# Keeping the feature rows resident in SBUF across both layers of a two-layer graph-attention kernel, with two mask buffers and relocated second-layer scratch

A Trainium2 kernel in raw Bass, reviewed for correctness before it was run.

## The reference

~~~python
import numpy as np
import jax
import jax.numpy as jnp
def _softmax(x, axis=-1):
    return jax.nn.softmax(x, axis=axis)
def _gelu(x):
    return jax.nn.gelu(x, approximate=True)
def _silu(x):
    return jax.nn.silu(x)
def _sigmoid(x):
    return jax.nn.sigmoid(x)
def _layernorm(x, axis=-1, eps=1e-05):
    m = jnp.mean(x, axis=axis, keepdims=True)
    v = jnp.var(x, axis=axis, keepdims=True)
    return (x - m) / jnp.sqrt(v + eps)
def _scatter_add(tgt, idx, src, axis=0):
    return tgt.at[idx].add(src)
def _segment_sum(src, seg, n):
    return jax.ops.segment_sum(src, seg, n)
kernel_name = 'mk_adj_preln_d2_adj_r2_c309c0'
def setup_inputs(seed: int=0):
    np.random.seed(seed)
    _w = jnp.asarray
    def _rec_inputs():
        import jax
        import jax.numpy as jnp
        _gk = jax.random.key(seed)
        x = -0.000929 + 1 * jax.random.normal(jax.random.fold_in(_gk, 1), (8192, 128), jnp.float32)
        _a = jax.random.bernoulli(jax.random.fold_in(_gk, 2), 0.000976562, (8192, 8192))
        adj = _a.astype(jnp.int32)
        return (x, adj)
    x, adj = _rec_inputs()
    def _L0_gnn_setup():
        import jax, jax.numpy as jnp
        import numpy as np
        N = 4096
        IN_F = 128
        N_HID = 64
        OUT_F = 128
        NEG = -9000000000000000.0
        def _xavier(key, shape, gain=1.414):
            fan_in, fan_out = shape
            a = gain * np.sqrt(6.0 / (fan_in + fan_out))
            return jax.random.uniform(key, shape, jnp.float32, -a, a)
        key = jax.random.key(seed)
        k_h, k_adj, k_ws, k_wt, k_wc = jax.random.split(key, 5)
        h = jax.random.normal(k_h, (N, IN_F), dtype=jnp.float32)
        adj = jax.random.randint(k_adj, (N, N), 0, 2, dtype=jnp.int32)
        Ws = _xavier(k_ws, (IN_F, N_HID))
        Wt = _xavier(k_wt, (IN_F, N_HID))
        Wc = _xavier(k_wc, (IN_F, OUT_F))
        return {'h': h, 'adj': adj, 'Ws': Ws, 'Wt': Wt, 'Wc': Wc}
    _L0_gnn_all = _L0_gnn_setup()
    _L0_gnn_in = {k: v for k, v in _L0_gnn_all.items() if k in ('Ws', 'Wt', 'Wc')}
    del _L0_gnn_all
    def _L1_gnn_setup():
        import jax, jax.numpy as jnp
        import numpy as np
        N = 4096
        IN_F = 128
        OUT_F = 128
        ALPHA = 0.2
        NEG_INF = -9000000000000000.0
        key = jax.random.key(seed)
        k1, k2, k3, k4 = jax.random.split(key, 4)
        h = jax.random.normal(k1, (N, IN_F), dtype=jnp.float32)
        adj = jax.random.randint(k2, (N, N), 0, 2, dtype=jnp.int32)
        W = jax.random.normal(k3, (IN_F, OUT_F), dtype=jnp.float32) * (1.0 / np.sqrt(IN_F))
        limit = 1.414 * np.sqrt(6.0 / (2 * OUT_F + 1))
        a = jax.random.uniform(k4, (2 * OUT_F, 1), dtype=jnp.float32, minval=-limit, maxval=limit)
        return {'h': h, 'adj': adj, 'W': W, 'a': a}
    _L1_gnn_all = _L1_gnn_setup()
    _L1_gnn_in = {k: v for k, v in _L1_gnn_all.items() if k in ('W', 'a')}
    del _L1_gnn_all
    return {'x': x, 'adj': adj, 'L0_gnn_Ws': _L0_gnn_in['Ws'], 'L0_gnn_Wt': _L0_gnn_in['Wt'], 'L0_gnn_Wc': _L0_gnn_in['Wc'], 'L1_gnn_W': _L1_gnn_in['W'], 'L1_gnn_a': _L1_gnn_in['a']}
def reference(x, adj, L0_gnn_Ws, L0_gnn_Wt, L0_gnn_Wc, L1_gnn_W, L1_gnn_a):
    import jax
    import jax.numpy as jnp
    def _L0_gnn_ref(h, adj, Ws, Wt, Wc):
        import jax, jax.numpy as jnp
        import numpy as np
        N = 4096
        IN_F = 128
        N_HID = 64
        OUT_F = 128
        NEG = -9000000000000000.0
        def _xavier(key, shape, gain=1.414):
            fan_in, fan_out = shape
            a = gain * np.sqrt(6.0 / (fan_in + fan_out))
            return jax.random.uniform(key, shape, jnp.float32, -a, a)
        Whs = h @ Ws
        Wht = h @ Wt
        e = jnp.einsum('nh,mh->nm', Whs, Wht)
        z = jnp.where(adj > 0, e, jnp.asarray(NEG, e.dtype))
        alpha = jax.nn.softmax(z, axis=-1)
        Whc = h @ Wc
        h_prime = alpha @ Whc
        return h_prime
    def _L1_gnn_ref(h, adj, W, a):
        import jax, jax.numpy as jnp
        import numpy as np
        N = 4096
        IN_F = 128
        OUT_F = 128
        ALPHA = 0.2
        NEG_INF = -9000000000000000.0
        Wh = h @ W
        a1 = a[:OUT_F, 0]
        a2 = a[OUT_F:, 0]
        s1 = Wh @ a1
        s2 = Wh @ a2
        e = jax.nn.leaky_relu(s1[:, None] + s2[None, :], negative_slope=ALPHA)
        masked = jnp.where(adj > 0, e, NEG_INF)
        attention = jax.nn.softmax(masked, axis=1)
        h_prime = attention @ Wh
        return jax.nn.elu(h_prime)
    h = jnp.maximum(_layernorm(x, axis=-1), 0.0)
    x = x + _L0_gnn_ref(h, adj, L0_gnn_Ws, L0_gnn_Wt, L0_gnn_Wc)
    h = jnp.maximum(_layernorm(x, axis=-1), 0.0)
    x = x + _L1_gnn_ref(h, adj, L1_gnn_W, L1_gnn_a)
    return x
_drawn_inputs = setup_inputs
def setup_inputs(seed=0):
    import zlib
    import numpy as np
    out = dict(_drawn_inputs(seed))
    spreads = {}
    factors = {}
    for name, (base, spread) in spreads.items():
        noise = np.random.default_rng([zlib.crc32(name.encode()), seed]).standard_normal(out[name].shape)
        drawn = base * np.exp(spread * noise) if base else spread * noise
        out[name] = jnp.asarray(drawn.astype(out[name].dtype))
    for name, factor in factors.items():
        out[name] = (out[name] * factor).astype(out[name].dtype)
    return out
~~~

## The kernel before

This version passed the check below.

Parts that the change does not touch are left out, as marked.

~~~python
import math
from contextlib import ExitStack
import numpy as np
import concourse.bass as bass
from concourse import mybir
F32 = mybir.dt.float32
F16 = mybir.dt.float16
BF16 = mybir.dt.bfloat16
F8 = mybir.dt.float8e4
I32 = mybir.dt.int32
U32 = mybir.dt.uint32
ALU = mybir.AluOpType
ACT = mybir.ActivationFunctionType
AX_X = mybir.AxisListType.X
P = 128
D = 128
NHID = 64
STEPS = 8
LAG = 10
PRE = 16.0
SCORE = PRE * PRE
OFF = float(2 ** 53)
LOWEST = -3.0e38
FLOOR = -float(2 ** 40)
SLOPE = 0.2
SHIFT = 50.0
UNIT = 2.0 ** -90
NONE = 2.0 ** 84
DEPTH = 30.0
EPS = 1e-5
S2_LIMIT = 4.5
S1_LIMIT = 40.0
W_LIMIT = 4.0
BD = 32.0
VW = D + 1
MASK_LEAD = 2
SLOT = 32
QB = P // SLOT
XW = D + 4
BENT = (6, 7)
TOP_LIMIT = float(2 ** 50)
def gnn_kernel(nc, x, xB, adj, adjB, Ws, Wt, Wc, W1, a1, out, x_mid, sel, sel_pick):
    N = x.shape[0]
    TILES = N // P
    CW = N // STEPS
    MW = 2 * CW
    MCH = N // MW
    GW = 4 * P
    GROUPS = N // GW
    NB = TILES
    SB = NB // QB
    QCH = NB // 4
    assert CW == 2 * GW and TILES == 64 and D == P
    with ExitStack() as ctx:
        def sb(name, shape, dt):
            return ctx.enter_context(nc.sbuf_tensor(name, shape, dt))
        def pb(name, shape, dt):
            return ctx.enter_context(nc.psum_tensor(name, shape, dt))
        def sem(name):
            return ctx.enter_context(nc.semaphore(name))
        arena = sb("arena", [P, 6 * N], F32)
        def part(start, words, dt=F32):
            view = arena[:, start:start + words]
            return view if dt == F32 else view.bitcast(dt)
        ADJ, VALS, KP, QQ, MASK, CC, POSX, VS, PT, K2, MS, END, TOP = (
            0, 8192, 16384, 20480, 28672, 32768, 34816, 36864, 40992, 43040, 44064, 45088, 46080)
        y_rows = part(ADJ, N).rearrange("p (t d) -> p t d", d=D)
        c_vals = part(VALS, 8192, F16).rearrange("p (b v) -> p b v", v=2 * D)
        kp = part(KP, 4096, F16).rearrange("p (b k) -> p b k", k=2 * NHID)
        cq_hi = part(QQ, 4096, F16)
        cq_lo = part(QQ + 4096, 4096, F16)
        MASK_AT = (MASK, MASK + 2048, ADJ + 4096, ADJ + 6144)
        mask_8 = [part(at, 2048, F8).rearrange("p (b n) -> p b n", n=P) for at in MASK_AT]
        mask_u = [part(at, 2048, U32).rearrange("p (b w) -> p b w", w=P // 4) for at in MASK_AT]
        pick = part(CC, 1024, F8).rearrange("p (u b s) -> p u b s", u=2, s=SLOT)
        pick_w = part(CC, 1024, F16).rearrange("p (u n) -> p u n", u=2)
        posx = part(POSX, NB // 2, F16)
        pos_top = part(POSX + NB // 2, NB // 2, F16)
        v_sel = part(VS, 2 * SB * VW).rearrange("p (r s v) -> p r s v", r=2, v=VW)
        p_T = part(PT, 2048)
        k_sel = part(K2, 1024, F16)
# ... lines 82 to 92 left out
        off_i = part(TOP + 2752, P // 2, BF16)
        ones_b = part(TOP + 2816, P // 2, BF16)
        slot_i = part(TOP + 2880, SLOT, I32)
        slots = part(TOP + 2912, SLOT // 2, F16)
        ind = part(TOP + 2992, NB // 2, F16)
        wv = part(VALS, NB * XW, F16).rearrange("p (b l v) -> p b l v", l=2, v=XW)
        assert NB * XW <= QQ - VALS
        r_row = part(QQ, N)
        bdv = part(MASK, 2 * 4 * XW).rearrange("p (r i v) -> p r i v", r=2, v=XW)
        ca_rep = part(MASK + 8 * XW, 2 * P).rearrange("p (k n) -> p k n", k=2)
        x1_sel = part(VS, 2 * SB * XW).rearrange("p (r s v) -> p r s v", r=2, v=XW)
        W1A = VS + 2 * SB * XW
        w_raw = [part(at, 2048).rearrange("p (s n) -> p s n", n=P) for at in (W1A, 5120)]
        w_msk = part(W1A + 2048, 4096).rearrange("p (r s n) -> p r s n", r=2, n=P)
        assert W1A + 6144 <= TOP + 2304 and 5120 + 2048 <= VALS
        m_in = part(MASK + 2048, 1024, F16).rearrange("p (r n) -> p r n", r=2)
        m_in8 = part(MASK + 2048, 1024, F8).rearrange("p (r s n) -> p r s n", r=2, n=P)
        tot = part(0, STEPS * VW).rearrange("p (n v) -> p n v", v=VW)
        x8 = part(2048, STEPS * D).rearrange("p (n d) -> p n d", d=D)
        y8 = part(3072, STEPS * D).rearrange("p (n d) -> p n d", d=D)
        e8 = part(4096, STEPS * D).rearrange("p (n d) -> p n d", d=D)
        z = part(0, 2 * N).rearrange("p (b n) -> p b n", b=2)
        adj_sb = part(2 * N, N, I32).rearrange("p (j n) -> p j n", j=MCH)
        off_sb = part(3 * N, N // 4, BF16).rearrange("p (b n) -> p b n", b=4)
        vals = part(3 * N + N // 4, N, F16).rearrange("p (t v) -> p t v", v=2 * D)
        QK = 4 * N + N // 4
        qk = part(QK, 3 * N // 2, F16).rearrange("p (k n) -> p k n", k=3)
        q_hi, q_lo, k_hl = qk[:, 0, :], qk[:, 1, :], qk[:, 2, :]
        s_row = part(QK, N)
        p_hi = part(5 * N + 3 * N // 4, N // 8, F16).rearrange("p (r n) -> p r n", r=4)
        p_lo = part(5 * N + 7 * N // 8, N // 8, F16).rearrange("p (r n) -> p r n", r=4)
        ga_rep = part(QK + N, 2 * P).rearrange("p (k n) -> p k n", k=2)
        x_all = [part(at, N).rearrange("p (t d) -> p t d", d=D) for at in (VS, ADJ, N, N)]
        X_LOADS = (1, None, 2, 3)
        h_sb = [part(at, 2 * GW).rearrange("p (b n) -> p b n", b=2) for at in (TOP, TOP, 0, 0)]
        hT_sb = [part(at + 2 * GW, 2 * GW).rearrange("p (b n) -> p b n", b=2) for at in (TOP, TOP, 0, 0)]
        a_reps = [None, ca_rep, None, ga_rep]
        x_midB = x_mid.rearrange("(p t) d -> p t d", p=P)
        SPANS = [((0, 16), (16, 32), (32, 64)), ((0, 48), (48, 64)), ((0, TILES),), ((0, TILES),)]
        BEFORE = [0, 3, 5, 6]
        EARLY = 2
        PREFIX_AT = (11, 15)
        x_t = sb("x_t", [P, 2, D], F32)
        y_t = sb("y_t", [P, 2, D], F32)
        u_t = sb("u_t", [P, 4, D], F32)
        ident = sb("ident", [P, P], F32)
        w_sb = sb("w_sb", [P, 3, P], F32)
# ... lines 140 to 174 left out
        KV = NHID + D
# ... lines 176 to 222 left out
        mean_ready = sem("mean_ready")
        rows_ready = sem("rows_ready")
        parts_made = sem("parts_made")
        decided = sem("decided")
        compared = sem("compared")
        differ_ready = sem("differ_ready")
        differ_ps = sem("differ_ps")
        decided_redo = sem("decided_redo")
        adj_in = [[sem(f"adj_in{b}_{c}") for c in range(4)] for b in range(2)]
        adj_early = [[sem(f"adj_early{b}_{c}") for c in range(4)] for b in range(2)]
        evac_settled = sem("evac_settled")
        ind_max = sem("ind_max")
        ind_ready = sem("ind_ready")
        pre_ready = sem("pre_ready")
        posx_ready = sem("posx_ready")
        pick_ready = sem("pick_ready")
        pos_kept = sem("pos_kept")
        pick_out = [sem(f"pick_out{b}") for b in range(2)]
        kg_done = sem("kg_done")
        k_evac = sem("k_evac")
        vg_done = sem("vg_done")
        v_evac = sem("v_evac")
        mg_done = sem("mg_done")
# ... lines 246 to 248 left out
        part_max = sem("part_max")
        mx_ready = sem("mx_ready")
        mx_turned = sem("mx_turned")
        top_done = sem("top_done")
        max_done = sem("max_done")
        p_done = sem("p_done")
        pv_done = sem("pv_done")
        inv_done = sem("inv_done")
        y_ready = sem("y_ready")
        x_in = [sem(f"x_in{b}") for b in range(2)]
        y_out = [sem(f"y_out{b}") for b in range(2)]
        m_ld = [sem(f"m_ld{b}") for b in range(2)]
        pick_ld = [sem(f"pick_ld{b}") for b in range(2)]
        xg_done = sem("xg_done")
        xg_evac = sem("xg_evac")
        w_made = sem("w_made")
        bend_done = sem("bend_done")
        act_settled = sem("act_settled")
        w_act = sem("w_act")
        w_ready = sem("w_ready")
        xv_done = sem("xv_done")
        tot_in = sem("tot_in")
        fin0_done = sem("fin0_done")
        fin1_done = sem("fin1_done")
        h8_ready = sem("h8_ready")
        h8_exp = sem("h8_exp")
        x8_in = sem("x8_in")
        elu_part = sem("elu_part")
        y8_ready = sem("y8_ready")
        y8_out = sem("y8_out")
        g_adj_in = [sem(f"g_adj_in{j}") for j in range(MCH)]
        mask_act = sem("mask_act")
        mask_pool = sem("mask_pool")
        g_sc_ready = sem("g_sc_ready")
        masked = sem("masked")
        max_ready = sem("max_ready")
# ... lines 285 to 298 left out
        PREP = TILES // 4
        HALF = STEPS // 2
        BATCHES = [(j, 0, STEPS) for j in range(STEPS - 1)] + [(STEPS - 1, 0, HALF), (STEPS - 1, HALF, STEPS)]
        NGRP = 4
        def wait(eng, s, value):
            if not (isinstance(value, int) and value <= 0):
                eng.wait_ge(s, value)
        def within(t, lo, hi):
            return not isinstance(t, int) or lo <= t < hi
        def tile_sweep(eng, step, fetched=True):
# ... lines 309 to 356 left out
        def _(sp):
            def load_rows(src, mode, quarters=range(4)):
                n = TILES // 4
                for q in quarters:
                    rows = slice(q * n, (q + 1) * n)
                    sp.dma_start(x_all[mode][:, rows, :], src[:, rows, :]).then_inc(xall_in[q], 16)
            def load_weights():
                sp.dma_start(w_sb[:, 0, 0:NHID], Ws).then_inc(w_in, 16)
                sp.dma_start(w_sb[:, 0, NHID:2 * NHID], Ws).then_inc(w_in, 16)
                sp.dma_start(w_sb[:, 1, 0:NHID], Wt).then_inc(w_in, 16)
                sp.dma_start(w_sb[:, 1, NHID:2 * NHID], Wt).then_inc(w_in, 16)
                sp.dma_start(w_sb[:, 2, :], Wc).then_inc(w_in, 16)
                with nc.allow_non_contiguous_dma(reason="256 numbers"):
                    sp.dma_start(a_sb[:, :], a1.rearrange("(k d) o -> d (k o)", k=2)).then_inc(w_in, 16)
            def load_x(t, b):
                sp.dma_start(x_t[:, b, :], x[bass.ts(t, P), :]).then_inc(x_in[b], 16)
            def store_y(t, b):
                sp.wait_ge(y_ready, t + 1)
                sp.dma_start(x_midB[:, bass.ds(t, 1), :].rearrange("p o d -> p (o d)"),
                             y_rows[:, bass.ds(t, 1), :].rearrange("p o d -> p (o d)")).then_inc(y_out[b], 16)
            def store_mask(t, b):
                sp.wait_ge(m_evac, t * 4 + 4)
                sp.dma_start(sel[bass.ds(t, 1), :, :].rearrange("o p n -> p (o n)"),
                             m_sel[:, b, :, :].rearrange("p s w -> p (s w)")).then_inc(m_out[b], 16)
            def store_pick(t, b):
                sp.wait_ge(pick_ready, t + 1)
                sp.dma_start(sel_pick[bass.ds(t, 1), :, :].rearrange("o p n -> p (o n)"), pick_w[:, b, :]
                             ).then_inc(pick_out[b], 16)
            def tile_io(i, b):
                if there(i, 1):
                    store_pick(i - 1, 1 - b)
                if there(i, 2):
                    store_mask(i - 2, b)
                if there(i, 4):
                    store_y(i - 4, b)
                if within(i, 4, TILES + 2):
                    load_x(i - 2, b)
                if isinstance(i, int) and i == 4:
                    sp.wait_ge(mean_ready, 1)
                    sp.dma_start(w_sb[:, 0, :], W1).then_inc(w_in, 16)
            load_rows(xB, 0, (0,))
            load_weights()
            load_rows(xB, 0, (1, 2, 3))
            load_x(0, 0)
            load_x(1, 1)
            tile_sweep(sp, tile_io, fetched=False)
            sp.wait_ge(y_out[0], 16 * (TILES // 2))
            sp.wait_ge(y_out[1], 16 * (TILES // 2))
            sp.wait_ge(m_out[0], 16 * (TILES // 2))
            sp.wait_ge(m_out[1], 16 * (TILES // 2))
            sp.wait_ge(pick_out[0], 16 * (TILES // 2))
            sp.wait_ge(pick_out[1], 16 * (TILES // 2))
            def load_selection(t, b):
                wait(sp, xg_done, t * 6 - 6)
                sp.dma_start(pick_w[:, b, :], sel_pick[bass.ds(t, 1), :, :].rearrange("o p n -> p (o n)")
                             ).then_inc(pick_ld[b], 16)
                wait(sp, w_ready, t * 2 - 2)
                sp.dma_start(m_in[:, b, :], sel[bass.ds(t, 1), :, :].rearrange("o p n -> p (o n)")
                             ).then_inc(m_ld[b], 16)
            for t in range(2):
                load_selection(t, t)
            def selected_keys():
                def batch_io(j, u):
                    if j or u >= 2:
                        load_selection(j * STEPS + u, u % 2)
                    if u == 6:
                        wait(sp, y8_ready, j)
                        sp.dma_start(x8[:, :, :], x_midB[:, bass.ts(j, STEPS), :]).then_inc(x8_in, 16)
                        if not isinstance(j, int) or j:
                            sp.dma_start(out[bass.ts(j - 1, CW), :].rearrange("(n p) d -> p n d", p=P), y8[:, :, :]
                                         ).then_inc(y8_out, 16)
                def last_store():
                    for k in range(2):
                        at = slice(k * HALF, k * HALF + HALF)
                        rows = slice((STEPS - 1) * CW + k * HALF * P, (STEPS - 1) * CW + (k + 1) * HALF * P)
                        sp.wait_ge(y8_ready, STEPS + k)
                        sp.dma_start(out[rows, :].rearrange("(n p) d -> p n d", p=P), y8[:, at, :]
                                     ).then_inc(y8_out, 16)
                    sp.wait_ge(y8_out, 16 * (STEPS + 1))
                batch_sweep(batch_io, last_store)
            def layer_io(layer):
                base = layer * TILES
                src, dst = (x, x_mid) if layer == 0 else (x_mid, out)
                def row_io(t, b, load_adj=True, load_x=True, store=True):
                    tau = t + base
                    if load_adj:
                        for j in range(MCH):
                            wait(sp, mask_act, tau * MCH + (j + 1 - MCH))
                            wait(sp, mask_pool, tau * MCH + (j + 1 - MCH))
                            sp.dma_start(adj_sb[:, j, :],
                                         adj[bass.ts(t, P), j * MW:(j + 1) * MW]).then_inc(g_adj_in[j], 16)
                    wait(sp, g_y_ready, tau - 2)
                    if load_x:
                        sp.dma_start(x_t[:, 1 - b, :], src[bass.ts(t - 1, P), :]).then_inc(g_x_in[1 - b], 16)
                    if store:
                        sp.dma_start(dst[bass.ts(t - 3, P), :], y_t[:, 1 - b, :]).then_inc(g_y_out[1 - b], 16)
                row_io(0, 0, load_x=False, store=False)
                row_io(1, 1, store=False)
# ... lines 455 to 474 left out
        def _(pool):
            nc.gpsimd.memset(ident[:, :], 0.0).then_inc(ident0, 1)
            pool.wait_ge(ident0, 1)
            nc.gpsimd.affine_select(out=ident[:, :], in_=ident[:, :], compare_op=ALU.not_equal, fill=1.0,
                                    base=0, pattern=[[-1, P]], channel_multiplier=1).then_inc(ident_ready, 1)
            nc.gpsimd.memset(tri_f[:, :], 1.0).then_inc(tri0, 1)
            pool.wait_ge(tri0, 1)
            nc.gpsimd.affine_select(out=tri_f[:, :], in_=tri_f[:, :], compare_op=ALU.is_ge, fill=0.0,
                                    base=0, pattern=[[1, P]], channel_multiplier=-1).then_inc(const_pool, 1)
# ... lines 484 to 486 left out
            def make_h(G, b, mode):
                tiles = range(G * NGRP + 2, G * NGRP + NGRP)
                for k, (lo, hi) in enumerate(SPANS[mode]):
                    if lo <= tiles[0] < hi:
                        pool.wait_ge(rstd_ready, BEFORE[mode] + k + 1)
                if mode == 0:
                    pool.wait_ge(xall_in[G // 4], 16)
                else:
                    pool.wait_ge(y_ready, (G + 1) * NGRP)
                wait(pool, hT_ps_ready, mode * PREP + G - 1)
                for i, tile in enumerate(tiles):
                    last = nc.gpsimd.tensor_scalar(h_sb[mode][:, b, (2 + i) * P:(3 + i) * P], x_all[mode][:, tile, :],
                                                   rstd[:, 2, tile:tile + 1], rstd[:, 3, tile:tile + 1],
                                                   ALU.mult, ALU.add)
                last.then_inc(h_pool, 1)
            def load_chunk(t, c):
                if t >= 4:
                    last = t - 2 if t >= 6 else t - 4
                    pool.wait_ge(mg_done, last * 4 + (c + 1))
                landed = adj_early if 2 <= t < 4 else adj_in
                pool.dma_start(mask_8[t if t < 4 else t % 2][:, c * QCH:(c + 1) * QCH, :], adjB[t, c, :, :, :]
                               ).then_inc(landed[t % 2][c], 16)
            pool.wait_ge(xall_in[3], 16)
            for c in range(4):
                load_chunk(0, c)
            for G in range(PREP):
                make_h(G, G % 2, 0)
                if G < 12:
                    load_chunk(1 + G // 4, G % 4)
            for t in range(4, TILES):
                for c in range(4):
                    load_chunk(t, c)
            for G in range(PREP):
                make_h(G, G % 2, 1)
            def mask(tau, m):
                pool.wait_ge(g_adj_in[m // 2], 16 * (tau + 1))
                wait(pool, masked, tau * STEPS + (m - 3))
                pool.sem_inc(pool_settled, 1)
                nc.gpsimd.tensor_scalar(off_sb[:, m % 4, :], adj_sb[:, m // 2, CW:2 * CW], 0.0, OFF,
                                        ALU.is_le, ALU.mult).then_inc(mask_pool, 1)
            def masks(layer):
# ... lines 528 to 537 left out
        def _(pe):
# ... lines 539 to 584 left out
            def prepare(mode):
# ... lines 586 to 590 left out
                for b in range(2):
                    if mode == 1 and b == 1:
                        pe.wait_ge(y_ready, TILES)
                    project(b, b, base, mode)
                    transpose_h(b + 2, b, mode)
# ... lines 596 to 618 left out
            def pick_values(t, b, g):
                wait(pe, v_evac, t * 4 + g)
                settle()
                for s in range(4):
                    for l in range(2):
                        for j in range(QB):
                            k = (g * 4 + s) * QB + j
                            last = nc.tensor.matmul(vg_ps[j * SLOT:(j + 1) * SLOT, s * D:(s + 1) * D],
                                                    pick[:, b, k, :], c_vals[:, k, l * D:(l + 1) * D],
                                                    start=(l == 0), stop=(l == 1), skip_group_check=True)
                last.then_inc(vg_done, 1)
            def pick_mask(t, b, q):
                if q == 0:
                    pe.wait_ge(pick_ready, t + 1)
                wait(pe, m_evac, t * 4 + q)
                settle()
                mask = mask_8[t if isinstance(t, int) and t < 4 else b]
                for s in range(4):
                    for j in range(QB):
                        k = (q * 4 + s) * QB + j
                        last = nc.tensor.matmul(mg_ps[j * SLOT:(j + 1) * SLOT, s * P:(s + 1) * P],
                                                pick[:, b, k, :], mask[:, k, :],
                                                start=True, stop=True, skip_group_check=True)
                last.then_inc(mg_done, 1)
            def scores(t, b, q):
                pe.wait_ge(k_evac, t * 4 + (q + 1))
# ... lines 645 to 657 left out
            def turn_maximum(t):
                pe.wait_ge(mx_ready, t + 1)
                wait(pe, y_ready, t - 1)
                nc.tensor.transpose(mx_ps, mx_b[:, :], ident[:, :]).then_inc(mx_turned, 1)
            def weigh(t, b, g):
                pe.wait_ge(p_done, t * 2 + (g // 2 + 1))
                pe.wait_ge(v_evac, t * 4 + (g + 1))
                if g == 0:
                    wait(pe, y_ready, t)
                    pe.wait_ge(top_done, min(t + 2, TILES) if isinstance(t, int) else t + 2)
                    nc.tensor.matmul(pv_ps, ones_b[:, :], mean_rows[0], start=True, stop=False, skip_group_check=True)
                for k in range(4):
# ... lines 670 to 839 left out
        def _(act):
# ... lines 841 to 859 left out
            def copy_hT(G, b, base):
# ... lines 861 to 863 left out
                nc.scalar.activation(hT_sb[mode][:, b, :], tr_ps[:, b, :] if mode else ctr_ps[b], ACT.Relu,
                                     accum_out=h_sums[:, mode, bass.ds(G, 1)]).then_inc(hT_ready, 1)
            def high_parts(G, b, base, mode):
                act.wait_ge(proj_ready, G + base + 1)
# ... lines 868 to 887 left out
            def rows(G, mode):
# ... lines 889 to 893 left out
                else:
                    act.wait_ge(y_ready, (G + 1) * NGRP)
                make_h(G, G % 2, mode)
            def second_preparation():
# ... lines 898 to 958 left out
            def take_values(t, b, g):
                act.wait_ge(vg_done, t * 4 + (g + 1))
                wait(act, pv_done, t * 4 + (g - 7))
                nc.scalar.activation(v_sel[:, b, 4 * g:4 * g + 4, 0:D],
                                     vg_ps.rearrange("p (s v) -> p s v", v=D), ACT.Copy).then_inc(v_evac, 1)
            def take_mask(t, b, q):
                act.wait_ge(mg_done, t * 4 + (q + 1))
                if q == 0:
                    wait(act, m_out[b], (t - b) * 8)
# ... lines 968 to 1004 left out
            def take_rows(t, b, g):
                act.wait_ge(xg_done, t * 6 + (g + 1))
                n = min(3, SB - 3 * g)
                nc.scalar.activation(x1_sel[:, b, 3 * g:3 * g + n, :].rearrange("p s v -> p (s v)"),
                                     xg_ps[g % 3][:, 0:n * XW], ACT.Copy).then_inc(xg_evac, 1)
            for g in range(6):
                take_rows(0, 0, g)
            def bend(t, b, h):
# ... lines 1013 to 1026 left out
                last.then_inc(w_act, 1)
            def take_sum(t, b, u, batch):
                act.wait_ge(xv_done, t * 2 + 2)
                if u == 0:
                    wait(act, h8_ready, batch)
                nc.scalar.activation(tot[:, u, :], xv_ps[b], ACT.Copy).then_inc(tot_in, 1)
            def exp_h(j):
                at = slice(*BATCHES[j][1:])
                act.wait_ge(h8_ready, j + 1)
                nc.scalar.activation(e8[:, at, :], y8[:, at, :], ACT.Exp).then_inc(h8_exp, 1)
            def selected_keys():
                def step(j, u):
# ... lines 1039 to 1054 left out
                batch_sweep(step, last)
            def mask(tau, m):
                act.wait_ge(g_adj_in[m // 2], 16 * (tau + 1))
                wait(act, masked, tau * STEPS + (m - 3))
# ... lines 1059 to 1116 left out
        def _(dve):
# ... lines 1118 to 1131 left out
            def row_moments(mode, tile):
                nc.vector.bn_stats(stat[:, tile, :], x_all[mode][:, tile, :]).then_inc(moments, 1)
            def all_moments(mode, q):
                quarter = TILES // 4
# ... lines 1136 to 1143 left out
            def variances(mode, k):
                lo, hi = SPANS[mode][k]
                at = slice(lo, hi)
                dve.wait_ge(moments, TILES * mode + hi)
                link(nc.vector.tensor_tensor(rstd[:, 0, at], stat[:, at, 1], stat[:, at, 4], ALU.subtract))
                nc.vector.tensor_tensor(mean2[:, at], stat[:, at, 1], stat[:, at, 4], ALU.add)
# ... lines 1150 to 1152 left out
                link(nc.vector.scalar_tensor_tensor(rstd[:, 1, at], rstd[:, 1, at], 1.0 / D, rstd[:, 2, at],
                                                    ALU.mult, ALU.add))
                nc.vector.tensor_scalar(rstd[:, 1, at], rstd[:, 1, at], EPS, None, ALU.add).then_inc(var_ready, 1)
            def scales(mode, k):
                at = slice(*SPANS[mode][k])
# ... lines 1158 to 1227 left out
                    if more:
                        copy_hT(G + 2, b, mode)
                for b in range(2):
                    group(b, b, True)
                group_sweep(dve, mode, lambda G, b: group(G, b, True))
                group(PREP - 2, 0, False)
                group(PREP - 1, 1, False)
            def indicate(t, b, h):
                for c in (2 * h, 2 * h + 1):
                    if isinstance(t, int) and t < 4:
                        dve.wait_ge((adj_in if t < 2 else adj_early)[b][c], 16)
                    else:
                        dve.wait_ge(adj_in[b][c], (t - b) * 8)
                at = slice(2 * h * QCH, (2 * h + 2) * QCH)
                mask = mask_u[t if isinstance(t, int) and t < 4 else b]
                nc.vector.reduce_max(ind_raw[:, at], mask[:, at, :], AX_X).then_inc(ind_max, 1)
                if h == 1:
                    dve.wait_ge(ind_max, t * 2 + 2)
                    nc.vector.tensor_scalar(ind[:, :], ind_raw, 0.0, None, ALU.is_gt).then_inc(ind_ready, 1)
            def place(t, src):
                dve.wait_ge(pre_ready, t + 1)
                dve.wait_ge(ind_ready, t + 1)
                wait(dve, pos_kept, t)
                nc.vector.tensor_tensor(posx, src, ind, ALU.mult).then_inc(posx_ready, 1)
            def make_pick(t, b):
                dve.wait_ge(posx_ready, t + 1)
                wait(dve, vg_done, t * 4 - 4)
                wait(dve, pick_out[b], (t - b) * 8)
                settle()
# ... lines 1257 to 1260 left out
                wait(dve, pos_kept, t)
                nc.vector.tensor_tensor(pos_top, pos_top, posx, ALU.max).then_inc(pos_kept, 1)
            def part_maximum(t, h):
                dve.wait_ge(sc_done, t * 4 + (2 * h + 2))
# ... lines 1265 to 1271 left out
            def maximum(t):
                dve.wait_ge(mx_turned, t + 1)
                nc.vector.reduce_max(row_max[:, bass.ds(t, 1)], mx_ps, AX_X).then_inc(top_done, 1)
                dve.wait_ge(top_done, t + 1)
                wait(dve, p_done, t * 2)
                nc.vector.tensor_scalar(neg_max[:, 0:1], row_max[:, bass.ds(t, 1)], -1.0 / SCORE, SHIFT, ALU.mult, ALU.add
                                        ).then_inc(max_done, 1)
            def denominator(t):
                dve.wait_ge(pv_done, t * 4 + 4)
                settle()
                nc.vector.reciprocal(invs[:, bass.ds(t, 1)], pv_ps[:, D:VW]).then_inc(inv_done, 1)
            def finish(t, b):
                dve.wait_ge(inv_done, t + 1)
                dve.wait_ge(x_in[b], (t - b) * 8 + 16)
                own = y_rows[:, bass.ds(t, 1), :].rearrange("p o d -> p (o d)")
                nc.vector.scalar_tensor_tensor(own, pv_ps[:, 0:D], invs[:, bass.ds(t, 1)], x_t[:, b, :],
                                               ALU.mult, ALU.add).then_inc(y_ready, 1)
                dve.wait_ge(y_ready, t + 1)
                nc.vector.bn_stats(stat[:, bass.ds(t, 1), :].rearrange("p o f -> p (o f)"), own
                                   ).then_inc(moments, 1)
            def tile_step(i, b):
                e, a, c, d = i - 1, i - 2, i - 3, i - 4
                if isinstance(i, int) and i < EARLY:
                    return
                if there(i, 3):
# ... lines 1297 to 1307 left out
                if isinstance(i, int) and i == TILES + 2:
                    dve.wait_ge(mg_done, TILES * 4)
                    turn_weights(0, mg_ps)
                    variances(1, 0)
# ... lines 1312 to 1377 left out
            def mean_parts(rows, left, done):
# ... lines 1379 to 1386 left out
                nc.vector.memset(rows[64:96, D:VW], 0.0)
                nc.vector.memset(rows[0:32, D:VW], UNIT).then_inc(rows_ready, 1)
            def turn_weights(k, src):
                dve.wait_ge(w_in, 96 + 112 * k)
# ... lines 1391 to 1462 left out
            def finish_a(j):
                batch, lo, hi = BATCHES[j]
                at = slice(lo, hi)
                dve.wait_ge(tot_in, batch * STEPS + hi)
                nc.vector.tensor_scalar(no_edge[:, 1, batch * STEPS + lo:batch * STEPS + hi], tot[:, at, D],
                                        1.0 / NONE, None, ALU.is_le).then_inc(fin0_done, 1)
                wait(dve, h8_ready, j)
                nc.vector.reciprocal(fin[:, 2, at], tot[:, at, D]).then_inc(fin1_done, 1)
                wait(dve, y8_out, batch * 16)
                dve.wait_ge(fin1_done, j + 1)
                nc.vector.tensor_tensor(y8[:, at, :], tot[:, at, 0:D],
                                        fin[:, 2, at].unsqueeze(2).to_broadcast([P, hi - lo, D]),
                                        ALU.mult).then_inc(h8_ready, 1)
            def above_zero(j):
                batch, lo, hi = BATCHES[j]
                at = slice(lo, hi)
                dve.wait_ge(h8_ready, j + 1)
                dve.wait_ge(x8_in, batch * 16 + 16)
                nc.vector.scalar_tensor_tensor(x8[:, at, :], y8[:, at, :], 0.0, x8[:, at, :], ALU.max, ALU.add
                                               ).then_inc(elu_part, 1)
            def below_zero(j):
                at = slice(*BATCHES[j][1:])
                dve.wait_ge(h8_exp, j + 1)
                nc.vector.tensor_scalar(e8[:, at, :], e8[:, at, :], 1.0, -1.0, ALU.min, ALU.add).then_inc(elu_part, 1)
            def finish_b(j):
                at = slice(*BATCHES[j][1:])
                dve.wait_ge(elu_part, j * 2 + 2)
                nc.vector.tensor_tensor(y8[:, at, :], x8[:, at, :], e8[:, at, :], ALU.add).then_inc(y8_ready, 1)
            def selected_keys():
                mean_parts(mean_rows[1], mean_v[:, 1, :], chain_rows)
                def step(j, u):
                    weights(j * STEPS + u, u % 2)
                    if not isinstance(j, int) or j:
                        if u == 0:
                            finish_a(j - 1)
                        if u == 2:
                            above_zero(j - 1)
# ... lines 1500 to 1509 left out
                def last():
# ... lines 1511 to 1514 left out
                    finish_b(STEPS)
                    dve.wait_ge(y8_ready, STEPS + 1)
                    dve.wait_ge(differ_ps, 1)
                    nc.vector.tensor_scalar(redo[:, :], ps[:, 6, 0:1], 0.0, None, ALU.is_gt
                                            ).then_inc(decided_redo, 1)
                batch_sweep(step, last)
            def layer_steps(layer):
# ... lines 1522 to 1541 left out
                def row_finish(t, b):
# ... lines 1543 to 1549 left out
                    if layer == 0:
# ... lines 1551 to 1554 left out
                        nc.vector.scalar_tensor_tensor(y_t[:, b, :], hi, inv[:, 1:2], u_t[:, 0, :],
                                                       ALU.mult, ALU.add).then_inc(g_y_ready, 1)
                    else:
                        chained(t, off + 2, nc.vector.tensor_scalar(u_t[:, 0, :], lo, inv[:, 1:2], None, ALU.mult))
# ... lines 1559 to 1561 left out
                def elu(t, b):
# ... lines 1563 to 1570 left out
                    nc.vector.scalar_tensor_tensor(y_t[:, b, :], u_t[:, 3, :], -1.0, u_t[:, 0, :],
                                                   ALU.add, ALU.add).then_inc(g_y_ready, 1)
                def step(t, b, c):
                    tau = t + base
# ... lines 1575 to 1579 left out
                    for i in range(2):
# ... lines 1581 to 1587 left out
                        if i == 0 and within(t, 0, TILES):
# ... lines 1589 to 1595 left out
                            else:
# ... lines 1597 to 1600 left out
                                nc.vector.scalar_tensor_tensor(given, s_row[:, at], s1_cur[:, b, 0:1], given,
                                                               ALU.add, ALU.max).then_inc(leaky_done, 1)
                                dve.wait_ge(leaky_done, t * STEPS + (c + 1))
                            settle()
# ... lines 1605 to 1645 left out
_INS = ["x", "xB", "adj", "adjB", "L0_gnn_Ws", "L0_gnn_Wt", "L0_gnn_Wc", "L1_gnn_W", "L1_gnn_a"]
# ... lines 1647 to 1649 left out
def kernel(**inputs):
# ... lines 1651 to 1656 left out
    for name in _INS:
# ... lines 1658 to 1665 left out
        args.append(nc.dram_tensor(f"in_{name}", a.shape, _mybir.dt.from_np(a.dtype), kind="ExternalInput").ap())
    shape = inputs["x"].shape
    out = nc.dram_tensor("out_x", shape, _mybir.dt.float32, kind="ExternalOutput").ap()
    x_mid = nc.dram_tensor("x_mid", shape, _mybir.dt.float32, kind="Internal").ap()
    sel = nc.dram_tensor("sel", (shape[0] // P, P, 1024), _mybir.dt.float16, kind="Internal").ap()
    sel_pick = nc.dram_tensor("sel_pick", (shape[0] // P, P, 1024), _mybir.dt.float16, kind="Internal").ap()
# ... lines 1672 to 1675 left out
~~~

## The change

The rows of x are loaded once into the area that later holds the first layer's output. The first layer adds its result onto them in place, and the second layer takes its residual from the same rows. This removes the per-tile reload of x, the store of the middle rows to DRAM and their reload per batch. To make room, the mask prefetch shrinks from four buffers to two, and the second layer's scratch (`tot`, `y8`, `e8`, `w_raw[1]`) moves to areas that the first layer has finished with.

~~~diff
--- before.py
+++ after.py
@@ -68,9 +68,9 @@
         c_vals = part(VALS, 8192, F16).rearrange("p (b v) -> p b v", v=2 * D)
         kp = part(KP, 4096, F16).rearrange("p (b k) -> p b k", k=2 * NHID)
         cq_hi = part(QQ, 4096, F16)
         cq_lo = part(QQ + 4096, 4096, F16)
-        MASK_AT = (MASK, MASK + 2048, ADJ + 4096, ADJ + 6144)
+        MASK_AT = (MASK, MASK + 2048)
         mask_8 = [part(at, 2048, F8).rearrange("p (b n) -> p b n", n=P) for at in MASK_AT]
         mask_u = [part(at, 2048, U32).rearrange("p (b w) -> p b w", w=P // 4) for at in MASK_AT]
         pick = part(CC, 1024, F8).rearrange("p (u b s) -> p u b s", u=2, s=SLOT)
         pick_w = part(CC, 1024, F16).rearrange("p (u n) -> p u n", u=2)
@@ -101,17 +101,17 @@
         bdv = part(MASK, 2 * 4 * XW).rearrange("p (r i v) -> p r i v", r=2, v=XW)
         ca_rep = part(MASK + 8 * XW, 2 * P).rearrange("p (k n) -> p k n", k=2)
         x1_sel = part(VS, 2 * SB * XW).rearrange("p (r s v) -> p r s v", r=2, v=XW)
         W1A = VS + 2 * SB * XW
-        w_raw = [part(at, 2048).rearrange("p (s n) -> p s n", n=P) for at in (W1A, 5120)]
+        w_raw = [part(at, 2048).rearrange("p (s n) -> p s n", n=P) for at in (W1A, VALS + NB * XW)]
         w_msk = part(W1A + 2048, 4096).rearrange("p (r s n) -> p r s n", r=2, n=P)
-        assert W1A + 6144 <= TOP + 2304 and 5120 + 2048 <= VALS
+        E8 = VALS + NB * XW + 2048
+        assert W1A + 6144 <= TOP + 2304 and E8 + STEPS * D <= QQ
         m_in = part(MASK + 2048, 1024, F16).rearrange("p (r n) -> p r n", r=2)
         m_in8 = part(MASK + 2048, 1024, F8).rearrange("p (r s n) -> p r s n", r=2, n=P)
-        tot = part(0, STEPS * VW).rearrange("p (n v) -> p n v", v=VW)
-        x8 = part(2048, STEPS * D).rearrange("p (n d) -> p n d", d=D)
-        y8 = part(3072, STEPS * D).rearrange("p (n d) -> p n d", d=D)
-        e8 = part(4096, STEPS * D).rearrange("p (n d) -> p n d", d=D)
+        tot = part(POSX + NB, STEPS * VW).rearrange("p (n v) -> p n v", v=VW)
+        y8 = part(CC + 1024, STEPS * D).rearrange("p (n d) -> p n d", d=D)
+        e8 = part(E8, STEPS * D).rearrange("p (n d) -> p n d", d=D)
         z = part(0, 2 * N).rearrange("p (b n) -> p b n", b=2)
         adj_sb = part(2 * N, N, I32).rearrange("p (j n) -> p j n", j=MCH)
         off_sb = part(3 * N, N // 4, BF16).rearrange("p (b n) -> p b n", b=4)
         vals = part(3 * N + N // 4, N, F16).rearrange("p (t v) -> p t v", v=2 * D)
@@ -121,14 +121,13 @@
         s_row = part(QK, N)
         p_hi = part(5 * N + 3 * N // 4, N // 8, F16).rearrange("p (r n) -> p r n", r=4)
         p_lo = part(5 * N + 7 * N // 8, N // 8, F16).rearrange("p (r n) -> p r n", r=4)
         ga_rep = part(QK + N, 2 * P).rearrange("p (k n) -> p k n", k=2)
-        x_all = [part(at, N).rearrange("p (t d) -> p t d", d=D) for at in (VS, ADJ, N, N)]
+        x_all = [part(at, N).rearrange("p (t d) -> p t d", d=D) for at in (ADJ, ADJ, N, N)]
         X_LOADS = (1, None, 2, 3)
         h_sb = [part(at, 2 * GW).rearrange("p (b n) -> p b n", b=2) for at in (TOP, TOP, 0, 0)]
         hT_sb = [part(at + 2 * GW, 2 * GW).rearrange("p (b n) -> p b n", b=2) for at in (TOP, TOP, 0, 0)]
         a_reps = [None, ca_rep, None, ga_rep]
-        x_midB = x_mid.rearrange("(p t) d -> p t d", p=P)
         SPANS = [((0, 16), (16, 32), (32, 64)), ((0, 48), (48, 64)), ((0, TILES),), ((0, TILES),)]
         BEFORE = [0, 3, 5, 6]
         EARLY = 2
         PREFIX_AT = (11, 15)
@@ -228,9 +227,8 @@
         differ_ready = sem("differ_ready")
         differ_ps = sem("differ_ps")
         decided_redo = sem("decided_redo")
         adj_in = [[sem(f"adj_in{b}_{c}") for c in range(4)] for b in range(2)]
-        adj_early = [[sem(f"adj_early{b}_{c}") for c in range(4)] for b in range(2)]
         evac_settled = sem("evac_settled")
         ind_max = sem("ind_max")
         ind_ready = sem("ind_ready")
         pre_ready = sem("pre_ready")
@@ -254,10 +252,8 @@
         p_done = sem("p_done")
         pv_done = sem("pv_done")
         inv_done = sem("inv_done")
         y_ready = sem("y_ready")
-        x_in = [sem(f"x_in{b}") for b in range(2)]
-        y_out = [sem(f"y_out{b}") for b in range(2)]
         m_ld = [sem(f"m_ld{b}") for b in range(2)]
         pick_ld = [sem(f"pick_ld{b}") for b in range(2)]
         xg_done = sem("xg_done")
         xg_evac = sem("xg_evac")
@@ -271,9 +267,8 @@
         fin0_done = sem("fin0_done")
         fin1_done = sem("fin1_done")
         h8_ready = sem("h8_ready")
         h8_exp = sem("h8_exp")
-        x8_in = sem("x8_in")
         elu_part = sem("elu_part")
         y8_ready = sem("y8_ready")
         y8_out = sem("y8_out")
         g_adj_in = [sem(f"g_adj_in{j}") for j in range(MCH)]
@@ -367,14 +362,8 @@
                 sp.dma_start(w_sb[:, 1, NHID:2 * NHID], Wt).then_inc(w_in, 16)
                 sp.dma_start(w_sb[:, 2, :], Wc).then_inc(w_in, 16)
                 with nc.allow_non_contiguous_dma(reason="256 numbers"):
                     sp.dma_start(a_sb[:, :], a1.rearrange("(k d) o -> d (k o)", k=2)).then_inc(w_in, 16)
-            def load_x(t, b):
-                sp.dma_start(x_t[:, b, :], x[bass.ts(t, P), :]).then_inc(x_in[b], 16)
-            def store_y(t, b):
-                sp.wait_ge(y_ready, t + 1)
-                sp.dma_start(x_midB[:, bass.ds(t, 1), :].rearrange("p o d -> p (o d)"),
-                             y_rows[:, bass.ds(t, 1), :].rearrange("p o d -> p (o d)")).then_inc(y_out[b], 16)
             def store_mask(t, b):
                 sp.wait_ge(m_evac, t * 4 + 4)
                 sp.dma_start(sel[bass.ds(t, 1), :, :].rearrange("o p n -> p (o n)"),
                              m_sel[:, b, :, :].rearrange("p s w -> p (s w)")).then_inc(m_out[b], 16)
@@ -386,23 +375,16 @@
                 if there(i, 1):
                     store_pick(i - 1, 1 - b)
                 if there(i, 2):
                     store_mask(i - 2, b)
-                if there(i, 4):
-                    store_y(i - 4, b)
-                if within(i, 4, TILES + 2):
-                    load_x(i - 2, b)
                 if isinstance(i, int) and i == 4:
                     sp.wait_ge(mean_ready, 1)
                     sp.dma_start(w_sb[:, 0, :], W1).then_inc(w_in, 16)
             load_rows(xB, 0, (0,))
             load_weights()
             load_rows(xB, 0, (1, 2, 3))
-            load_x(0, 0)
-            load_x(1, 1)
             tile_sweep(sp, tile_io, fetched=False)
-            sp.wait_ge(y_out[0], 16 * (TILES // 2))
-            sp.wait_ge(y_out[1], 16 * (TILES // 2))
+            sp.wait_ge(vg_done, TILES * 4)
             sp.wait_ge(m_out[0], 16 * (TILES // 2))
             sp.wait_ge(m_out[1], 16 * (TILES // 2))
             sp.wait_ge(pick_out[0], 16 * (TILES // 2))
             sp.wait_ge(pick_out[1], 16 * (TILES // 2))
@@ -418,14 +400,12 @@
             def selected_keys():
                 def batch_io(j, u):
                     if j or u >= 2:
                         load_selection(j * STEPS + u, u % 2)
-                    if u == 6:
-                        wait(sp, y8_ready, j)
-                        sp.dma_start(x8[:, :, :], x_midB[:, bass.ts(j, STEPS), :]).then_inc(x8_in, 16)
-                        if not isinstance(j, int) or j:
-                            sp.dma_start(out[bass.ts(j - 1, CW), :].rearrange("(n p) d -> p n d", p=P), y8[:, :, :]
-                                         ).then_inc(y8_out, 16)
+                    if u == 6 and j:
+                        sp.wait_ge(y8_ready, j)
+                        sp.dma_start(out[bass.ts(j - 1, CW), :].rearrange("(n p) d -> p n d", p=P), y8[:, :, :]
+                                     ).then_inc(y8_out, 16)
                 def last_store():
                     for k in range(2):
                         at = slice(k * HALF, k * HALF + HALF)
                         rows = slice((STEPS - 1) * CW + k * HALF * P, (STEPS - 1) * CW + (k + 1) * HALF * P)
@@ -499,22 +479,20 @@
                                                    rstd[:, 2, tile:tile + 1], rstd[:, 3, tile:tile + 1],
                                                    ALU.mult, ALU.add)
                 last.then_inc(h_pool, 1)
             def load_chunk(t, c):
-                if t >= 4:
-                    last = t - 2 if t >= 6 else t - 4
-                    pool.wait_ge(mg_done, last * 4 + (c + 1))
-                landed = adj_early if 2 <= t < 4 else adj_in
-                pool.dma_start(mask_8[t if t < 4 else t % 2][:, c * QCH:(c + 1) * QCH, :], adjB[t, c, :, :, :]
-                               ).then_inc(landed[t % 2][c], 16)
+                if t >= 2:
+                    pool.wait_ge(mg_done, (t - 2) * 4 + (c + 1))
+                pool.dma_start(mask_8[t % 2][:, c * QCH:(c + 1) * QCH, :], adjB[t, c, :, :, :]
+                               ).then_inc(adj_in[t % 2][c], 16)
             pool.wait_ge(xall_in[3], 16)
             for c in range(4):
                 load_chunk(0, c)
             for G in range(PREP):
                 make_h(G, G % 2, 0)
-                if G < 12:
-                    load_chunk(1 + G // 4, G % 4)
-            for t in range(4, TILES):
+                if G < 4:
+                    load_chunk(1, G)
+            for t in range(2, TILES):
                 for c in range(4):
                     load_chunk(t, c)
             for G in range(PREP):
                 make_h(G, G % 2, 1)
@@ -631,9 +609,9 @@
                 if q == 0:
                     pe.wait_ge(pick_ready, t + 1)
                 wait(pe, m_evac, t * 4 + q)
                 settle()
-                mask = mask_8[t if isinstance(t, int) and t < 4 else b]
+                mask = mask_8[b]
                 for s in range(4):
                     for j in range(QB):
                         k = (q * 4 + s) * QB + j
                         last = nc.tensor.matmul(mg_ps[j * SLOT:(j + 1) * SLOT, s * P:(s + 1) * P],
@@ -1233,14 +1211,11 @@
                 group(PREP - 2, 0, False)
                 group(PREP - 1, 1, False)
             def indicate(t, b, h):
                 for c in (2 * h, 2 * h + 1):
-                    if isinstance(t, int) and t < 4:
-                        dve.wait_ge((adj_in if t < 2 else adj_early)[b][c], 16)
-                    else:
-                        dve.wait_ge(adj_in[b][c], (t - b) * 8)
+                    dve.wait_ge(adj_in[b][c], (t - b) * 8 + 16)
                 at = slice(2 * h * QCH, (2 * h + 2) * QCH)
-                mask = mask_u[t if isinstance(t, int) and t < 4 else b]
+                mask = mask_u[b]
                 nc.vector.reduce_max(ind_raw[:, at], mask[:, at, :], AX_X).then_inc(ind_max, 1)
                 if h == 1:
                     dve.wait_ge(ind_max, t * 2 + 2)
                     nc.vector.tensor_scalar(ind[:, :], ind_raw, 0.0, None, ALU.is_gt).then_inc(ind_ready, 1)
@@ -1281,11 +1256,10 @@
                 settle()
                 nc.vector.reciprocal(invs[:, bass.ds(t, 1)], pv_ps[:, D:VW]).then_inc(inv_done, 1)
             def finish(t, b):
                 dve.wait_ge(inv_done, t + 1)
-                dve.wait_ge(x_in[b], (t - b) * 8 + 16)
                 own = y_rows[:, bass.ds(t, 1), :].rearrange("p o d -> p (o d)")
-                nc.vector.scalar_tensor_tensor(own, pv_ps[:, 0:D], invs[:, bass.ds(t, 1)], x_t[:, b, :],
+                nc.vector.scalar_tensor_tensor(own, pv_ps[:, 0:D], invs[:, bass.ds(t, 1)], own,
                                                ALU.mult, ALU.add).then_inc(y_ready, 1)
                 dve.wait_ge(y_ready, t + 1)
                 nc.vector.bn_stats(stat[:, bass.ds(t, 1), :].rearrange("p o f -> p (o f)"), own
                                    ).then_inc(moments, 1)
@@ -1476,19 +1450,21 @@
             def above_zero(j):
                 batch, lo, hi = BATCHES[j]
                 at = slice(lo, hi)
                 dve.wait_ge(h8_ready, j + 1)
-                dve.wait_ge(x8_in, batch * 16 + 16)
-                nc.vector.scalar_tensor_tensor(x8[:, at, :], y8[:, at, :], 0.0, x8[:, at, :], ALU.max, ALU.add
+                rows = y_rows[:, batch * STEPS + lo:batch * STEPS + hi, :]
+                nc.vector.scalar_tensor_tensor(rows, y8[:, at, :], 0.0, rows, ALU.max, ALU.add
                                                ).then_inc(elu_part, 1)
             def below_zero(j):
                 at = slice(*BATCHES[j][1:])
                 dve.wait_ge(h8_exp, j + 1)
                 nc.vector.tensor_scalar(e8[:, at, :], e8[:, at, :], 1.0, -1.0, ALU.min, ALU.add).then_inc(elu_part, 1)
             def finish_b(j):
-                at = slice(*BATCHES[j][1:])
+                batch, lo, hi = BATCHES[j]
+                at = slice(lo, hi)
+                rows = y_rows[:, batch * STEPS + lo:batch * STEPS + hi, :]
                 dve.wait_ge(elu_part, j * 2 + 2)
-                nc.vector.tensor_tensor(y8[:, at, :], x8[:, at, :], e8[:, at, :], ALU.add).then_inc(y8_ready, 1)
+                nc.vector.tensor_tensor(y8[:, at, :], rows, e8[:, at, :], ALU.add).then_inc(y8_ready, 1)
             def selected_keys():
                 mean_parts(mean_rows[1], mean_v[:, 1, :], chain_rows)
                 def step(j, u):
                     weights(j * STEPS + u, u % 2)
~~~

## The check

The check is the build for the chip, then a run in the instruction-level simulator with its race detector on. The run must end, and the outputs must be finite and agree with the reference within bounds. The ways it can end:

A. it passes
B. a data race: two accesses to the same memory (SBUF, PSUM or DRAM) that nothing orders, a PSUM bank conflict among them
C. a semaphore race: a wait that different increments can meet, or an increment or clear that is not ordered with a wait and can change what the wait sees
D. deadlock or hang: instructions wait on each other for ever, whether the build finds the cycle, the simulator stops, or the run times out
E. NaN or inf turns up in an output or on the way
F. wrong values: finite, but they differ from the reference by more than the check allows
G. a read of memory that was never written or still holds another tile's data, or an access out of bounds
H. the build refuses the kernel: no space, an operand or instruction that the hardware rules do not allow, or a check of the builder such as low-precision accumulation
I. the chip stops the program with an error

## The review, before the run

**In-place residual.** `x_all[0]` and `y_rows` are now both `part(ADJ, N)`, and `finish` uses `own` as input and output of one elementwise instruction.
- Values: `sel` and `sel_pick`, built from the first layer's keys, are reused with `y_rows` as keys. So `xB[:, t, :]` must hold rows t*128+p, the same rows the removed `load_x` fetched.
- Order: the DVE, ACT and Pool reads of `x_all[0]` feed the preparation. PE consumes that before any `pv_done`, and `finish` follows `pv_done` through `inv_done`. The landing of x is covered by `xall_in`, which the moments need.

**Second-layer rows.** `above_zero` overwrites a slice of `y_rows`.
- Its chain is `tot_in`, then `xv_done`, then PE, which has already consumed every mode 1 `make_h`. The DMA readers of `y_rows` are gone.
- `BATCHES[j]` needs an integer j, so the new slices are static.
- ELU is unchanged: max(y,0)+x in `rows`, then plus min(exp,1)-1.

**Arena offsets, in words.**
- `wv` ends at 8192+64*132 = 16640. `w_raw[1]` is 16640–18688 and `e8` is 18688–19712, below QQ at 20480.
- These lie in KP. Its last reader, the key gather of tile 63, precedes `pv_done` for that tile in PE order. `wv` already covered KP's first 256 words.
- `y8` is 33792–34816, just after `pick` (32768–33792) and ending at POSX.
- `tot` starts at 34880, after `posx` and `pos_top` (32 words each), and ends at 35912, before VS at 36864.
- The left-out views follow `k_sel` in offset order, so they probably sit at MS and above. This cannot be read directly.

**Mask buffers.** `load_chunk(t, c)` for t≥2 waits for `mg_done` at (t-2)*4+c+1. `pick_mask` quarter q reads blocks 16q to 16q+15, which is exactly chunk q. DVE's read in `indicate` precedes `pick_ready`, hence `mg_done`.

**`adj_in` counts.** Tile t is load number (t-b)/2+1 on `adj_in[b][c]`, so (t-b)*8+16 is exact for t = 0, 1, 2 and 63. Load t+2 cannot start before the wait for tile t has passed, so no foreign increment meets a wait.

**Deadlock at the start.** Pool now blocks at tile 2 on `mg_done` of tile 0, after all its mode 0 `make_h` work.
- The old code imposed the same t-2 rule from t=6, so the steady order of PE and DVE tolerates it.
- The danger would be an `indicate(2)` inside the preparation. `EARLY = 2` and the two entries of `PREFIX_AT` point to tiles 0 and 1 only, and both are still loaded by G=3.

**SP after the sweep.** `vg_done >= 256` replaces the `y_out` waits.
- The loads into `pick_w` need the last reads of `pick`. `make_pick` already treats `vg_done` as their end.
- The `m_out` waits cover the mask gathers and so also `m_in`, which lies over `mask_8[1]`. The `pick_out` waits cover the stores.
- The W1 load at i=4 loses `store_y(0)` ahead of it. It keeps `mean_ready` and `m_evac` of tile 2, which comes after PE's first projections.

**Output stores.** Seven stores at u=6 for j=1..7 plus two in `last_store` give 9*16 = 144, equal to the final wait. `finish_a` for the last batch needs 112, which is available.

**x_mid.** The fast path wrote it as `(p t)`, but the general path reads it in row order. The general path must therefore write its own copy, and dropping the fast-path store loses nothing.

**Build.** Both asserts hold: 47232 ≤ 48384 and 19712 ≤ 20480. `finish` now has three register-addressed operands, all ordinary. The removed semaphores have no visible remaining use.

**Least trust.** First, whether a left-out view uses CC+1024 or POSX+64. Second, where DVE first calls `indicate(2)`. The visible code argues for safe in both cases.

Chances: A 76%, B 8%, C 2%, D 6%, E 1%, F 3%, G 1%, H 2%, I 1%.

Forecast: A

## The result

The version passed the check. It also gave the right result on a Trainium2 chip.

## An earlier try

An earlier version of this change failed with a data race:

~~~text
RaceCondition: Single-core race (core 0)
WRITE(arena) without proper synchronization with prior op READ(arena) which is PE instruction #19822, but this WRITE is only synchronized with PE instructions through #19800. The current op is SDMA packets on HWDGE queue of SP (qSPDynamicHW) engines 0,1,2,3,4,5,6,7,8,9,10,11,12,13,14,15 (#141 on engine 0).
Prior Instruction I-4608 :  PE Matmult out=[dt.float32@ps_set+2560:[[4096, 32], [1, 128]]] in=[dt.float16@arena_set+16512:[[98304, 128], [1, 128]], dt.float8e4@arena_set+133120:[[196608, 128], [1, 32]]] start_tensor_calc=False stop_tensor_calc=True tile_size=(128, 32) tile_position=(0, 0) 
Current Instruction I-143 :  SP DMACopy out=[dt.float16@arena_set+66560:[[98304, 128], [1, 1024]]] in=[dt.float16@sel_pick_set+131072:[[1024, 128], [1, 1024]]] queue=qSPDynamicHW mode=Copy oob_is_err=True cce_op=AluOpType.bypass single_packet=False ant_dge_precooked=True  update:S[pick_ld1]+=16
~~~

From that version to this one:

~~~diff
--- before.py
+++ after.py
@@ -377,18 +377,19 @@
                 if there(i, 2):
                     store_mask(i - 2, b)
                 if isinstance(i, int) and i == 4:
                     sp.wait_ge(mean_ready, 1)
                     sp.dma_start(w_sb[:, 0, :], W1).then_inc(w_in, 16)
             load_rows(xB, 0, (0,))
             load_weights()
             load_rows(xB, 0, (1, 2, 3))
             tile_sweep(sp, tile_io, fetched=False)
+            sp.wait_ge(vg_done, TILES * 4)
             sp.wait_ge(m_out[0], 16 * (TILES // 2))
             sp.wait_ge(m_out[1], 16 * (TILES // 2))
             sp.wait_ge(pick_out[0], 16 * (TILES // 2))
             sp.wait_ge(pick_out[1], 16 * (TILES // 2))
             def load_selection(t, b):
                 wait(sp, xg_done, t * 6 - 6)
                 sp.dma_start(pick_w[:, b, :], sel_pick[bass.ds(t, 1), :, :].rearrange("o p n -> p (o n)")
                              ).then_inc(pick_ld[b], 16)
                 wait(sp, w_ready, t * 2 - 2)
~~~

## Why

**The hand-over of `pick` to the second layer.** This is the riskiest place, and the earlier try decides it. After the sweep, SP loads stored selections into `pick_w`, which lies over `pick` (both `part(CC, 1024, ...)`).

The first two loads have no guard of their own. `wait(sp, xg_done, t * 6 - 6)` asks for -6 and 0, and `wait` skips values at or below zero. So only waits that SP has passed earlier, in the sweep or after it, can order them.

The old `store_y`, in the sweep, and the `y_out` waits after it did so indirectly. `store_y` waited on SP itself for `y_ready`, `finish` for `inv_done`, `denominator` for `pv_done`, `weigh` for `v_evac`, and `take_values` for `vg_done`. Dropping the stores of the middle rows dropped that chain.

The message fits this exactly.
- The write is at fp16 offset 66560, which is word 33280 or CC+512: `pick_w[:, 1, :]`. Its source offset 131072 is tile 1 of `sel_pick`, and it raises `pick_ld1`, so it is `load_selection(1, 1)`.
- The matmul's fp8 operand at 133120 is the same word 33280: slot 1 of `pick`, block 0. Its fp16 operand at 16512 is word 8256, or VALS+64: the second half (`l` = 1) of `c_vals` block 0. That is `pick_values` with g = 0.

The remaining waits did not cover it. `pick_out` implies that `pick` was made and stored and, through the wait in `make_pick` for `vg_done` at `t * 4 - 4`, the value gathers of tiles 0 to 61. `m_out` implies the mask gathers through `m_evac` and `mg_done`. The message shows that SP was ordered after PE only through #19800, short of the gather #19822. The single added line `sp.wait_ge(vg_done, TILES * 4)` closes the gap. `pick_values` increments once per group, four groups per tile, so 256 is the last gather of the last tile.

**Rows that must survive.** `x_all[0]`, `x_all[1]` and `y_rows` share words 0 to 8191, and the residual is now read there in `finish` and `above_zero`. The old `tot` at 0 and `e8` at 4096 would have overwritten rows still needed: `e8` covers tiles 32 to 39. The old third and fourth mask buffers lay over tiles 32 to 63. Leaving any of them in place would have broken the kernel (not run).

The new places fit among the areas shown. `e8` is 18688 to 19712, below QQ at 20480. `y8` is 33792 to 34816, ending at POSX. `tot` starts at 34880, where `pos_top` ends, and ends at 35912, below VS.

**In-place update.** `finish` reads and writes the same `own`, after `inv_done`. In the second layer `above_zero` updates `rows`, and `finish_b` waits for `elu_part` at `j * 2 + 2` before reading them.

**Two mask buffers.** `load_chunk` waits for `mg_done` at `(t - 2) * 4 + (c + 1)`, and quarter q of `pick_mask` reads exactly chunk q.

Every tile now uses `adj_in[b][c]`, so tile t is load (t-b)/2+1 and needs (t-b)*8+16. The old `(t - b) * 8` relied on tiles 2 and 3 using `adj_early`. Kept unchanged, it would have let tile 2 pass at 16, tile 0's count (not run).

**Output counts.** Seven stores at u = 6 and two in `last_store` give 144, the final wait. The last `finish_a` needs 112, which the seven provide.

**Not settled.** The views in the left-out lines cannot be checked against the new offsets by reading; only the pass speaks for them. Nothing shown says whether the general path behind `redo` executed in the run.

## On a chip

The simulator pass alone leaves open how the engines and DMAs overlap at real speed; here the reported Trainium2 run also gave the right result, which covers that run only. For the reused mask slots the argument on a chip rests on the code, one `adj_in` semaphore per slot and chunk, and on the Trainium skill's page "DMA: Bandwidth & Descriptors", which says that two DMAs in flight on one semaphore can satisfy a wait early.

## The review in hindsight

The forecast was right. The deciding step was "`vg_done >= 256` replaces the `y_out` waits", together with "The loads into `pick_w` need the last reads of `pick`". The earlier try shows that this one wait separates a race from a pass.

The review also gave the right count for `adj_in`, matched mask chunks to quarters, and worked out the arena offsets.

Its thinnest step is the SP hand-over, which it closed briefly; it put the least trust in left-out views and the first `indicate(2)`, which could not be read. It did not list what the removed `store_y` and `y_out` waits had implied, nor note that `t * 6 - 6` makes the first two loads skip their own wait. Both were visible, and they show why SP needs such a wait there.

## What to carry to other kernels

When a store or load is removed, list everything that its own waits and the waits on its semaphore had ordered, including buffers that the transfer never touched. Here removing `store_y` and the `y_out` waits without a replacement left a DMA into `pick_w` unordered with matmuls still reading `pick`, and one wait on the readers' own semaphore repaired it. Look especially at the first trips of the next phase, where a guard of the form "trip minus something" asks for nothing.
